# A change to a kernel

A Trainium2 kernel in Tile for eight cores. Each change is traced through the code before it is run; then its result is given, and at the end why.

## The inputs

From the reference program:

~~~python
kernel_name = 'mk_prb_d1_jaxref_r8_e2b032'
_drawn_inputs = setup_float32
def setup_float32(seed: int=0):
    np.random.seed(seed)
    _w = jnp.asarray
    def _L0_attn_setup():
        import jax, jax.numpy as jnp
        import numpy as np
        B, S, E, H, D = (4, 256, 128, 16, 64)
        def _large_negative_number(dtype):
            return jnp.asarray(-0.7 * jnp.finfo(dtype).max, dtype=dtype)
        key = jax.random.key(0)
        k1, k2, k3 = jax.random.split(key, 3)
        x = jax.random.normal(k1, (B, S, E), dtype=jnp.float32)
        qkv_w = jax.random.normal(k2, (E, H, 3 * D), dtype=jnp.float32) * (1.0 / np.sqrt(E))
        qkv_b = jnp.zeros((H, 3 * D), dtype=jnp.float32)
        out_w = jax.random.normal(k3, (H, D, E), dtype=jnp.float32) * (1.0 / np.sqrt(H * D))
        out_b = jnp.zeros((E,), dtype=jnp.float32)
        return {'x': x, 'qkv_w': qkv_w, 'qkv_b': qkv_b, 'out_w': out_w, 'out_b': out_b}
    _L0_attn_in = _L0_attn_setup()
    def _L0_ffn_setup():
        import jax, jax.numpy as jnp
        import numpy as np
        DIM = 128
        def _reference_tuple_inner(x, W_r, W_k, W_v, mu_r, mu_k):
            B, T, C = x.shape
            x_prev = jnp.concatenate([jnp.zeros((B, 1, C), x.dtype), x[:, :-1, :]], axis=1)
            xr = mu_r * x + (1.0 - mu_r) * x_prev
            xk = mu_k * x + (1.0 - mu_k) * x_prev
            r = jax.nn.sigmoid(jnp.einsum('btc,dc->btd', xr, W_r))
            k = jnp.einsum('btc,dc->btd', xk, W_k)
            k_act = jnp.square(jax.nn.relu(k))
            out = r * jnp.einsum('btc,dc->btd', k_act, W_v)
            new_state = x[:, -1, :]
            return (out, new_state)
        key = jax.random.key(0)
        ks = jax.random.split(key, 6)
        B, T, C = (8, 256, DIM)
        x = jax.random.normal(ks[0], (B, T, C), dtype=jnp.float32)
        s = 1.0 / np.sqrt(C)
        W_r = jax.random.uniform(ks[1], (C, C), jnp.float32, -s, s)
        W_k = jax.random.uniform(ks[2], (C, C), jnp.float32, -s, s)
        W_v = jax.random.uniform(ks[3], (C, C), jnp.float32, -s, s)
        mu_r = jax.random.uniform(ks[4], (C,), jnp.float32)
        mu_k = jax.random.uniform(ks[5], (C,), jnp.float32)
        return {'x': x, 'W_r': W_r, 'W_k': W_k, 'W_v': W_v, 'mu_r': mu_r, 'mu_k': mu_k}
    _L0_ffn_in = _L0_ffn_setup()
    _d = {'L0_attn_x': _L0_attn_in['x'], 'L0_attn_qkv_w': _L0_attn_in['qkv_w'], 'L0_attn_qkv_b': _L0_attn_in['qkv_b'], 'L0_attn_out_w': _L0_attn_in['out_w'], 'L0_attn_out_b': _L0_attn_in['out_b'], 'L0_ffn_W_r': _L0_ffn_in['W_r'], 'L0_ffn_W_k': _L0_ffn_in['W_k'], 'L0_ffn_W_v': _L0_ffn_in['W_v'], 'L0_ffn_mu_r': _L0_ffn_in['mu_r'], 'L0_ffn_mu_k': _L0_ffn_in['mu_k']}
    _x0 = _d['L0_attn_x']
    _d['L0_attn_x'] = jax.random.normal(jax.random.fold_in(jax.random.key(0), 1), (16, 256, 128), dtype=_x0.dtype)
    del _x0
    return _d
def setup_float32(seed=0):
    import zlib
    import numpy as np
    out = dict(_drawn_inputs(seed))
    spreads = {'L0_attn_qkv_b': (0.0, 0.1), 'L0_attn_out_b': (0.0, 0.1)}
    factors = {'L0_ffn_W_r': 3.264, 'L0_ffn_mu_r': 6.42}
    for name, (base, spread) in spreads.items():
        noise = np.random.default_rng([zlib.crc32(name.encode()), seed]).standard_normal(out[name].shape)
        drawn = base * np.exp(spread * noise) if base else spread * noise
        out[name] = jnp.asarray(drawn.astype(out[name].dtype))
    for name, factor in factors.items():
        out[name] = (out[name] * factor).astype(out[name].dtype)
    return out
def setup_inputs():
    return {k: jnp.asarray(v).astype(jnp.bfloat16) for k, v in setup_float32(0).items()}
~~~

## The kernel

This version passes the check below.

~~~python
from concourse import bass, mybir
from concourse.kernels.custom_comms.operand import get_peer_info
from concourse.libnrt import ArmIdentity
from concourse.masks import make_identity
BF = mybir.dt.bfloat16
F32 = mybir.dt.float32
I32 = mybir.dt.int32
ALU = mybir.AluOpType
ACT = mybir.ActivationFunctionType
ENG = mybir.EngineType
P = 128
def input_shard_spec():
    return {"L0_attn_x": (("core_a", "core_b", "hbm"), None, None)}
def kernel(tc, ins, outs):
    nc = tc.nc
    with tc.sbuf_pool(name="const", bufs=1) as cp:
        with (
            tc.sbuf_pool(name="work", bufs=2) as wp,
            tc.psum_pool(name="psum", bufs=1) as pp,
            tc.manual_schedule(engines={ENG.PE, ENG.Activation, ENG.DVE, ENG.Pool, ENG.SP}),
        ):
            st = body(tc, nc, ins, outs, cp, wp, pp)
        n = nc.values_load(st["n_ok"][0:1, 0:1], min_val=0, max_val=8 * 64 * P)
        with tc.If(n < 8 * 64 * P):
            exact_softmax(tc, nc, ins, outs[0], st)
def exact_softmax(tc, nc, ins, out, st):
    xnT, w_sb, ident = st["xnT"], st["w_sb"], st["ident"]
    with (
        tc.sbuf_pool(name="slow", bufs=1) as cp,
        tc.sbuf_pool(name="slow_work", bufs=2) as wp,
        tc.psum_pool(name="slow_psum", bufs=1) as pp,
    ):
        woh = cp.tile([64, 16, P], BF, name="woh")
        nc.sync.dma_start(out=woh[:], in_=ins["L0_attn_out_w"][:, :, :].rearrange("h d e -> d h e"))
        acc = cp.tile([P, 2, 256], F32, name="acc")
        for b in range(2):
            bps = pp.tile([P, 256], F32, name="bps", tag="big", bufs=2)
            st["base"](bps[:], b, True)
            nc.vector.tensor_tensor(acc[:, b, :], bps[:], st["ff"][b][:], ALU.add)
        with tc.For_i(0, 16) as h:
            qk = cp.tile([64, 2, 2, 256], BF, name="qk_s")
            for i in range(2):
                ps = pp.tile([64, 2, 256], F32, name="qk_sp", tag="big", bufs=2)
                nc.tensor.matmul(ps[:], w_sb[:, i, bass.ds(h, 1), :].rearrange("p h d -> p (h d)"), xnT[:, :, 1:257], start=True, stop=(i == 1))
                if i == 0:
                    nc.tensor.matmul(ps[:], st["qb"][:, bass.ds(h, 1), :].rearrange("p h d -> p (h d)"), st["ones"][:].rearrange("p (b q) -> p b q", b=2), start=False, stop=True)
                nc.scalar.copy(qk[:, i], ps[:])
            v = cp.tile([P, 4, 64], BF, name="v_s")
            vps = pp.tile([P, 4, 64], F32, name="v_sp", tag="big", bufs=2)
            for t in range(4):
                nc.tensor.matmul(vps[:, t, :], xnT[:, t // 2, 1 + t % 2 * P:1 + t % 2 * P + P], w_sb[:, 2, bass.ds(h, 1), :].rearrange("p h d -> p (h d)"), start=True, stop=True)
            nc.scalar.copy(v[:], vps[:])
            for b in range(2):
                aTh = wp.tile([64, 256], BF, name="aTh", tag="aTh")
                for t in range(2):
                    n = (t + 1) * P
                    lps = pp.tile([P, 256], F32, name="lps", tag="lps", bufs=2)
                    nc.tensor.matmul(lps[:, 0:n], qk[:, 0, b, t * P:t * P + P], qk[:, 1, b, 0:n], start=True, stop=True)
                    s = wp.tile([P, 256], F32, name="s", tag="s")
                    nc.vector.tensor_scalar(s[:, 0:n], lps[:, 0:n], 0.125, None, ALU.mult)
                    nc.gpsimd.affine_select(s[:, t * P:n], s[:, t * P:n], pattern=[[-1, P]], compare_op=ALU.is_ge, fill=-3e38, base=0, channel_multiplier=1)
                    m = wp.tile([P, 2], F32, name="m", tag="m")
                    nc.vector.tensor_reduce(m[:, 0:1], s[:, 0:n], mybir.AxisListType.X, ALU.max)
                    nc.vector.tensor_scalar(m[:, 1:2], m[:, 0:1], -1.0, None, ALU.mult)
                    pr = wp.tile([P, 256], BF, name="pr_s", tag="pr_s")
                    l = wp.tile([P, 2], F32, name="l", tag="l")
                    nc.scalar.activation(pr[:, 0:n], s[:, 0:n], ACT.Exp, bias=m[:, 1:2], accum_out=l[:, 0:1])
                    nc.vector.reciprocal(l[:, 1:2], l[:, 0:1])
                    ptp = pp.tile([P, 2, P], BF, name="ptp", tag="ptp", bufs=1)
                    for k in range(t + 1):
                        nc.tensor.transpose(ptp[:, k, :], pr[:, k * P:k * P + P], ident[:])
                    pT = wp.tile([P, 2, P], BF, name="pT", tag="pT")
                    nc.vector.tensor_copy(pT[:, 0:t + 1], ptp[:, 0:t + 1])
                    aps = pp.tile([P, 64], F32, name="aps", tag="aps", bufs=1)
                    for k in range(t + 1):
                        nc.tensor.matmul(aps[:], pT[:, k, :], v[:, 2 * b + k, :], start=(k == 0), stop=(k == t))
                    a = wp.tile([P, 64], BF, name="a_s", tag="a_s")
                    nc.vector.tensor_scalar(a[:], aps[:], l[:, 1:2], None, ALU.mult)
                    atp = pp.tile([64, P], BF, name="atp", tag="atp", bufs=1)
                    nc.tensor.transpose(atp[:], a[:], ident[:])
                    nc.vector.tensor_copy(aTh[:, t * P:t * P + P], atp[:])
                ops = pp.tile([P, 256], F32, name="ops", tag="ops", bufs=1)
                for c in range(2):
                    nc.tensor.matmul(ops[:, c * P:(c + 1) * P], aTh[:, c:256 + c - 1:2], woh[:, bass.ds(h, 1), :].rearrange("p h e -> p (h e)"), start=True, stop=True)
                nc.vector.tensor_tensor(acc[:, b, :], acc[:, b, :], ops[:], ALU.add)
        for b in range(2):
            nc.vector.tensor_copy(st["mine"][b][:], acc[:, b, :])
        every = st["every"]
        with tc.collective(replica_groups=[list(range(8))], shared_outs=[every[0][:], every[1][:]], sems=1) as cc:
            inc = 0
            for b in range(2):
                inc += cc.remote_dma_broadcast_einops(every[b][:], st["mine"][b][:], remote_sem=cc.sems[0], repeat="R p f -> S p R f")
            cc.wait_inc(cc.sems[0], inc, acquire=[every[0][:], every[1][:]])
        for b in range(2):
            nc.sync.dma_start(
                out=out[:, :, :].rearrange("(r two) (p c) e -> two p r (c e)", two=2, c=2)[b],
                in_=every[b][:],
            )
ORDER = """
vo st:0 sq:0 tb bp ln:0 fo wm:0 wm:0 wm:0 wm:0 wm:0 wm:0 wm:0 wm:0 bt lt:0 be lc:0 fw wm:0 wm:0 qp:0 kp:0 qm:1
qh:0 ke:0 vm:0:0:1 st:1 qe:1:A lg:0 ve:0:0:1:D vm:0:0:0 ex:0 sq:1 lg:1 ve:0:0:0:D ex:1 mk:0:G ln:1:D qm:4
mk:1:G qm:3 qe:4:D qm:2 vm:0:1:0 qe:3:D qe:2:A qm:5 lg:4 ve:0:1:0:A qe:5:D lg:2 ex:4 lt:1 fm lc:1:D qm:7 ex:2
fe:D qm:9 mk:4:G vm:1:0:0 qe:7:D qm:6 ve:1:0:0:A mk:2:G qe:9:D lg:3 lg:7 ex:3 cm qe:6:D qm:8 ex:7 mk:3:G ce
av:1 qe:8:D vm:0:1:1 xr qm:12 ve:0:1:1:A rc:1 lg:6 mk:7:G nm:1 lg:8 ex:6 qe:12:D qm:10 av:4 qm:11 qe:10:D ex:8
mk:6:G av:3 rc:4 lg:5 qe:11:A rc:3 nm:4 mk:8:G lg:10 nm:3 ex:5 av:0 qm:15 rc:0 av:6 nm:0 ex:10 fa:0 mk:5:G
rc:6 qe:15:D qm:13 kr:0:A mk:10:G lg:11 nm:6 th:0 lg:15 qe:13:D ex:11 ka:0:G tr:0 av:5 cp:0:D av:2 ex:15
vm:1:0:1 mk:11:G rc:5 rc:2 av:7 nm:5 ve:1:0:1:A lg:13 rc:7 mk:15:G nm:2 lg:12 ex:13 nm:7 vm:1:1:1 av:8 tr:1
ve:1:1:1:A rc:8 av:11 mk:13:G nm:8 lg:9 cp:1:A rc:11 fb:0 nm:11 tr:3 ex:9 ff:0 qm:14 tr:2 cp:3:D ex:12
vm:1:1:0 mk:9:G qe:14:D oi:0 cp:2:A ve:1:1:0:D op:0:0 mk:12:G op:0:1 op:0:2 op:0:3 av:13 fi:0 av:9 lg:14 rc:13
rc:9 bx:0 nm:13 av:10 ex:14 sx:0 av:12 nm:9 fa:1 rc:10 rc:12 nm:10 mk:14:G tr:4 nm:12 kr:1:A tr:5 cp:4:D th:1
av:14 cp:5:A ka:1:D tr:6 rc:14 av:15 nm:14 cp:6:A oi:1 rc:15 op:1:0 nm:15 ts:14 fb:1 ts:15 cs:14:D op:1:1 ff:1
cs:15:A op:1:2 og:14 og:15 fi:1 bx:1 sx:1
"""
def body(tc, nc, ins, outs, cp, wp, pp):
    x, qkv_w, qkv_b = ins["L0_attn_x"], ins["L0_attn_qkv_w"], ins["L0_attn_qkv_b"]
    out_w, out_b = ins["L0_attn_out_w"], ins["L0_attn_out_b"]
    W_r, W_k, W_v = ins["L0_ffn_W_r"], ins["L0_ffn_W_k"], ins["L0_ffn_W_v"]
    mu_r, mu_k = ins["L0_ffn_mu_r"], ins["L0_ffn_mu_k"]
    out = outs[0]
    x_sb = cp.tile([P, 2, 2, P], BF, name="x_sb")
    w_sb = cp.tile([P, 3, 16, 64], BF, name="w_sb")
    b8 = cp.tile([8, 2, 3, 64], BF, name="b8")
    bc = cp.tile([8, 3, 2, 64], BF, name="bc")
    ffw = cp.tile([P, 3, P], BF, name="ffw")
    qb = cp.tile([1, 16, 64], BF, name="qb")
    muB = cp.tile([P, 2, P], BF, name="muB")
    obr = cp.tile([1, P], BF, name="obr")
    wo = cp.tile([P, 8, P], BF, name="wo")
    def load_x(b):
        nc.sync.dma_start(out=x_sb[:, b], in_=x[b, :, :].rearrange("(c p) e -> p c e", c=2))
    def load_w(c, lo, hi):
        nc.sync.dma_start(out=w_sb[:, c, lo:hi, :], in_=qkv_w[:, lo:hi, 64 * c:64 * c + 64])
    load_x(0)
    load_w(0, 0, 4)
    load_w(1, 0, 4)
    nc.sync.dma_start(out=b8[:].rearrange("g two c d -> g (two c d)"), in_=qkv_b[:, :].rearrange("(g two) e -> g (two e)", two=2))
    nc.sync.dma_start(out=ffw[:, 0, :], in_=W_r[:, :])
    nc.sync.dma_start(out=ffw[:, 1, :], in_=W_k[:, :])
    load_w(2, 0, 8)
    load_x(1)
    nc.sync.dma_start(out=qb[:], in_=qkv_b[:, 0:64].unsqueeze(0))
    load_w(0, 4, 16)
    load_w(1, 4, 16)
    nc.sync.dma_start(out=ffw[:, 2, :], in_=W_v[:, :])
    load_w(2, 8, 16)
    nc.sync.dma_start(out=wo[:], in_=out_w[:, :, :].rearrange("(g two) d e -> (two d) g e", two=2))
    nc.sync.dma_start(out=obr[:], in_=out_b[:].unsqueeze(0))
    xp = cp.tile([P, 2, 2, P], BF, name="xp")
    nc.sync.dma_start(out=xp[:].rearrange("p b c e -> p b (c e)"), in_=x[:, :, :].rearrange("b (p c) e -> p b (c e)", c=2))
    nc.scalar.preload_act_table(ACT.Sqrt)
    wz = cp.tile([P, 512], BF, name="wz")
    nc.vector.memset(wz[:], 0.0)
    xnT = cp.tile([P, 2, 257], BF, name="xnT")
    nc.vector.memset(xnT[:, :, 0:1], 0.0)
    eps = cp.tile([P, 1], F32, name="eps")
    nc.vector.memset(eps[:], 1e-5)
    std2 = cp.tile([P, 2], F32, name="std2")
    mhalf = cp.tile([P, 2], F32, name="mhalf")
    nc.vector.memset(mhalf[:], -0.5)
    ident = cp.tile([P, P], BF, name="ident")
    make_identity(nc, ident[:])
    nc.gpsimd.dma_start(out=muB[:, 0, :], in_=mu_r[:].partition_broadcast(P))
    nc.gpsimd.dma_start(out=muB[:, 1, :], in_=mu_k[:].partition_broadcast(P))
    ones = cp.tile([1, 512], BF, name="ones")
    nc.vector.memset(ones[:], 1.0)
    tri = cp.tile([P, P], BF, name="tri")
    nc.gpsimd.memset(tri[:], 3.3e38)
    nc.gpsimd.affine_select(tri[:], tri[:], pattern=[[1, P]], compare_op=ALU.is_ge, fill=0.0, base=0, channel_multiplier=-1)
    v_sb = cp.tile([P, 4, 16, 65], BF, name="v_sb")
    def misc(name, shape, dt):
        return pp.tile(shape, dt, name=name, tag="m", bufs=4)
    stats = cp.tile([P, 4, 6], F32, name="stats")
    mv = cp.tile([P, 4, 2], F32, name="mv")
    std = cp.tile([P, 2], F32, name="std")
    rstd = cp.tile([P, 4], F32, name="rstd")
    xn = cp.tile([P, 4, P], BF, name="xn")
    T = {}
    ITEMS = []
    for item in ORDER.split():
        name, *args = item.split(":")
        ITEMS.append((name, [int(a) if a.isdigit() else a for a in args]))
    ENG_OF = {(name, args[0]): args[1] for name, args in ITEMS if name == "qe"}
    def wm(_):
        ps = pp.tile([P, 512], F32, name="warm", tag="m", bufs=4)
        nc.tensor.matmul(ps[:], wz[:, 0:P], wz[:], start=True, stop=True)
    def st(b):
        for c in range(2):
            nc.vector.bn_stats(stats[:, 2 * b + c, :], x_sb[:, b, c, :])
        for c in range(2):
            nc.vector.bn_aggr(mv[:, 2 * b + c, :], stats[:, 2 * b + c, :])
    def sq(b):
        v = mv[:, 2 * b:2 * b + 2, 1]
        if b == 0:
            nc.scalar.activation(std[:], v, ACT.Sqrt, bias=eps[:])
        else:
            nc.gpsimd.tensor_scalar(std2[:], v, 1e-5, None, ALU.add)
            nc.gpsimd.tensor_tensor(rstd[:, 2:4], std2[:], mhalf[:], ALU.pow)
    def tb():
        nc.scalar.preload_act_table(ACT.Exp)
    def ln(b, e="D"):
        eng = nc.vector if e == "D" else nc.gpsimd
        if b == 0:
            nc.vector.reciprocal(rstd[:, 0:2], std[:])
        for c in range(2):
            t = 2 * b + c
            eng.tensor_scalar(xn[:, t, :], x_sb[:, b, c, :], mv[:, t, 0:1], rstd[:, t:t + 1], ALU.subtract, ALU.mult)
    def lt(b):
        T["tp", b] = tp = misc("tp", [P, 256], BF)
        for c in range(2):
            nc.tensor.transpose(tp[:, c * P:(c + 1) * P], xn[:, 2 * b + c, :], ident[:])
    def copy(eng, o, i):
        if eng == "A":
            nc.scalar.copy(o, i)
        else:
            nc.vector.tensor_copy(o, i)
    def lc(b, eng="D"):
        copy(eng, xnT[:, b, 1:257], T["tp", b][:])
    sT = cp.tile([P, 3, 8], F32, name="sT")
    bv = cp.tile([P, 8], BF, name="bv")
    def bp():
        nc.gpsimd.tensor_copy(bc[:], b8[:].rearrange("g two c d -> g c two d"))
    def bt():
        T["bt"] = ps = misc("sT_ps", [P, 3, 8], BF)
        for c in range(3):
            nc.tensor.transpose(ps[:, c, :], bc[:, c].rearrange("g two d -> g (two d)"), ident[:8, :8])
    def be():
        nc.vector.tensor_copy(sT[:], T["bt"][:])
        nc.vector.tensor_copy(bv[:], T["bt"][:, 2, :])
    def vo():
        nc.gpsimd.memset(v_sb[:, :, :, 64:65], 1.0)
    def vm(b, c, t):
        T["v", b, c, t] = ps = misc("v_ps", [P, 512], F32)
        nc.tensor.matmul(ps[:], xnT[:, b, 1 + t * P:1 + (t + 1) * P], w_sb[:, 2, 8 * c:8 * c + 8, :], start=True, stop=True)
    def ve(b, c, t, eng):
        o, i = v_sb[:, 2 * b + t, 8 * c:8 * c + 8, 0:64], T["v", b, c, t][:].rearrange("p (h d) -> p h d", h=8)
        copy(eng, o, i)
    def qm(u):
        T["q", u] = ps = misc("qk_ps", [P, 2, 256], F32)
        if ENG_OF["qe", u] == "A":
            b, g = divmod(u, 8)
            nc.tensor.matmul(ps[:, 0, :], w_sb[:, 0, 2 * g:2 * g + 2, :].rearrange("p h d -> p (h d)"), xnT[:, b, 1:257], start=True, stop=False)
            nc.tensor.matmul(ps[:, 0, :], qb[:, 2 * g:2 * g + 2, :].rearrange("p h d -> p (h d)"), ones[:, 0:256], start=False, stop=True)
        else:
            proj(ps[:, 0, :], u, 0)
        proj(ps[:, 1, :], u, 1)
    def proj(o, u, i):
        b, g = divmod(u, 8)
        nc.tensor.matmul(o, w_sb[:, i, 2 * g:2 * g + 2, :].rearrange("p h d -> p (h d)"), xnT[:, b, 1:257], start=True, stop=True)
    def qp(u):
        T["qa", u] = ps = misc("qa_ps", [P, 256], F32)
        proj(ps[:], u, 0)
    def kp(u):
        T["ka_", u] = ps = misc("ka_ps", [P, 256], F32)
        proj(ps[:], u, 1)
    def qe(u, eng):
        t = wp.tile([P, 2, 256], BF, name="qk", tag="qk", bufs=6)
        T["qq", u], T["kk", u] = t[:, 0], t[:, 1]
        if eng == "A":
            nc.scalar.copy(t[:], T["q", u][:])
        else:
            nc.vector.tensor_tensor(t[:], T["q", u][:], sT[:, 0:2, u % 8].unsqueeze(2).to_broadcast([P, 2, 256]), ALU.add)
    def qh(u):
        t = wp.tile([P, 256], BF, name="qq", tag="qq", bufs=2)
        T["qq", u] = t[:]
        nc.vector.tensor_tensor(t[:], T["qa", u][:], sT[:, 0, u % 8:u % 8 + 1].to_broadcast([P, 256]), ALU.add)
    def ke(u):
        t = wp.tile([P, 256], BF, name="kk", tag="kk", bufs=2)
        T["kk", u] = t[:]
        nc.scalar.activation(t[:], T["ka_", u][:], ACT.Identity, bias=sT[:, 1, u % 8:u % 8 + 1])
    def lg(u):
        qq, kk = T["qq", u], T["kk", u]
        T["lg", u] = o = pp.tile([P, 2, 512], F32, name="lg", tag="lg", bufs=2)
        for lo, hi, ks in ((0, 256, 0), (256, 384, 128)):
            for j in range(2):
                r = slice(64 * j, 64 * j + 64)
                nc.tensor.matmul(o[:, j, lo:hi], kk[r, ks:ks + 128], qq[r, 256 - (hi - lo):256], start=True, stop=True)
    def ex(u):
        T["pr", u] = pr = wp.tile([P, 2, 384], BF, name="pr", tag="pr", bufs=6)
        nc.scalar.activation(pr[:], T["lg", u][:, :, 0:384], ACT.Exp, scale=0.125)
    def mk(u, eng):
        dv = T["pr", u][:].rearrange("p j (c q) -> p j c q", c=3)[:, :, 0:3:2, :]
        if eng == "G":
            nc.gpsimd.affine_select(dv, dv, pattern=[[0, 2], [0, 2], [1, 128]], compare_op=ALU.is_ge, fill=0.0, base=0, channel_multiplier=-1)
        else:
            nc.vector.tensor_tensor(dv, dv, tri[:].unsqueeze(1).unsqueeze(1).to_broadcast([P, 2, 2, P]), ALU.min)
    rl = cp.tile([P, 16, 2, 2, 1], F32, name="rl")
    def av(u):
        b, g = divmod(u, 8)
        pr = T["pr", u]
        T["av", u] = o = pp.tile([P, 2, 2, 65], F32, name="av", tag="m", bufs=4)
        for j in range(2):
            h = 2 * g + j
            nc.tensor.matmul(o[:, 0, j, :], pr[:, j, 0:128], v_sb[:, 2 * b, h, :], start=True, stop=True)
            nc.tensor.matmul(o[:, 1, j, :], pr[:, j, 128:256], v_sb[:, 2 * b, h, :], start=True, stop=False)
            nc.tensor.matmul(o[:, 1, j, :], pr[:, j, 256:384], v_sb[:, 2 * b + 1, h, :], start=False, stop=True)
    def rc(u):
        nc.vector.reciprocal(rl[:, u], T["av", u][:, :, :, 64:65])
    def nm(u):
        T["at", u] = at = wp.tile([P, 2, 2, 64], BF, name="at", tag="at", bufs=8)
        nc.vector.tensor_tensor(at[:], T["av", u][:, :, :, 0:64], rl[:, u].to_broadcast([P, 2, 2, 64]), ALU.mult)
    aT = [cp.tile([P, 8, 256], BF, name="aT%d" % b) for b in range(2)]
    def tr(p):
        T["tr", p] = tps = pp.tile([P, 2, 256], BF, name="tps", tag="m", bufs=4)
        for i in range(2):
            for c in range(2):
                nc.tensor.transpose(tps[:, i, c * P:(c + 1) * P], T["at", 2 * p + i][:, c].rearrange("p j d -> p (j d)"), ident[:])
    def cp_(p, eng):
        b, g = divmod(2 * p, 8)
        copy(eng, aT[b][:, g:g + 2, :], T["tr", p][:])
    def ts(u):
        T["ts", u] = tps = pp.tile([P, 256], BF, name="tps1", tag="m", bufs=4)
        for c in range(2):
            nc.tensor.transpose(tps[:, c * P:(c + 1) * P], T["at", u][:, c].rearrange("p j d -> p (j d)"), ident[:])
    def cs(u, eng):
        b, g = divmod(u, 8)
        copy(eng, aT[b][:, g, :], T["ts", u][:])
    om = cp.tile([P, 2, P], F32, name="om")
    wm4 = cp.tile([P, 4, P], BF, name="wm4")
    wT = cp.tile([P, 5, P], BF, name="wT")
    def fo():
        nc.gpsimd.tensor_scalar(om[:], muB[:], -1.0, 1.0, ALU.mult, ALU.add)
    def fw():
        nc.gpsimd.tensor_tensor(wm4[:, 0:2], ffw[:, 0:2], muB[:], ALU.mult)
        nc.gpsimd.tensor_tensor(wm4[:, 2:4], ffw[:, 0:2], om[:], ALU.mult)
    def fm():
        T["fm"] = ps = misc("fps", [P, 5, P], BF)
        for i in range(4):
            nc.tensor.transpose(ps[:, i, :], wm4[:, i, :], ident[:])
        nc.tensor.transpose(ps[:, 4, :], ffw[:, 2, :], ident[:])
    def fe(eng):
        copy(eng, wT[:], T["fm"][:])
    def fa(b):
        T["fa", b] = ps = misc("kr_ps", [P, 512], F32)
        nc.tensor.matmul(ps[:, 0:256], wT[:, 1, :], xnT[:, b, 1:257], start=True, stop=False)
        nc.tensor.matmul(ps[:, 0:256], wT[:, 3, :], xnT[:, b, 0:256], start=False, stop=True)
        for c in range(2):
            o = ps[:, 256 + c * P:256 + (c + 1) * P]
            nc.tensor.matmul(o, xnT[:, b, 1 + c:257 + c - 1:2], wT[:, 0, :], start=True, stop=False)
            nc.tensor.matmul(o, xnT[:, b, c:256 + c - 1:2], wT[:, 2, :], start=False, stop=True)
    def kr(b, eng):
        T["kr", b] = o = wp.tile([P, 256], BF, name="kr", tag="kr", bufs=2)
        if eng == "A":
            nc.scalar.activation(o[:], T["fa", b][:, 0:256], ACT.Relu, scale=0.7071067811865476)
        else:
            nc.vector.tensor_scalar(o[:], T["fa", b][:, 0:256], 0.7071067811865476, 0.0, ALU.mult, ALU.max)
    def th(b):
        T["th", b] = o = wp.tile([P, 256], F32, name="th", tag="th", bufs=2)
        nc.scalar.activation(o[:], T["fa", b][:, 256:512], ACT.Tanh, scale=0.5)
    def ka(b, eng):
        T["ka", b] = o = wp.tile([P, 256], BF, name="ka", tag="ka", bufs=2)
        (nc.gpsimd if eng == "G" else nc.vector).tensor_tensor(o[:], T["kr", b][:], T["kr", b][:], ALU.mult)
    def fb(b):
        T["fb", b] = ps = misc("vps", [P, 256], F32)
        for c in range(2):
            nc.tensor.matmul(ps[:, c * P:(c + 1) * P], T["ka", b][:, c:256 + c - 1:2], wT[:, 4, :], start=True, stop=True)
    def ff(b):
        T["ff", b] = f = cp.tile([P, 256], F32, name="f%d" % b)
        nc.vector.scalar_tensor_tensor(f[:], T["th", b][:], 1.0, T["fb", b][:], ALU.add, ALU.mult)
    crow = cp.tile([1, P], F32, name="crow")
    chl = cp.tile([1, 2, P], BF, name="chl")
    def cm():
        T["cm"] = ps = misc("cb_ps", [1, P], F32)
        for g in range(8):
            nc.tensor.matmul(ps[:], bv[:, g:g + 1], wo[:, g, :], start=(g == 0), stop=(g == 7))
    def ce():
        nc.vector.tensor_tensor(crow[:], T["cm"][:], obr[:], ALU.add)
    def xr():
        nc.gpsimd.tensor_copy(chl[:, 0], crow[:])
        nc.gpsimd.tensor_tensor(chl[:, 1], crow[:], chl[:, 0], ALU.subtract)
    def base(o, b, stop):
        nc.tensor.matmul(o, ident[:], xp[:, b].rearrange("p c e -> p (c e)"), start=True, stop=False, skip_group_check=True)
        for i in range(2):
            nc.tensor.matmul(o.rearrange("p (c e) -> p c e", c=2), ones[:, 0:P], chl[:, i:i + 1, :].to_broadcast([1, 2, P]), start=False, stop=(stop and i == 1), skip_group_check=True)
    every = [cp.tile([P, 8, 256], BF, name="every%d" % b) for b in range(2)]
    mine = [cp.tile([P, 256], BF, name="mine%d" % b) for b in range(2)]
    def og(u):
        b, g = divmod(u, 8)
        o = T["op", b]
        for c in range(2):
            nc.tensor.matmul(
                o[:, c * P:(c + 1) * P], aT[b][:, g, c:256 + c - 1:2], wo[:, g, :],
                start=False, stop=(g == 7), skip_group_check=True,
            )
    def oi(b):
        T["op", b] = misc("oacc", [P, 256], F32)
        base(T["op", b][:], b, False)
    def op(b, i):
        og(8 * b + 2 * i)
        og(8 * b + 2 * i + 1)
    def fi(b):
        nc.vector.tensor_tensor(mine[b][:], T["op", b][:], T["ff", b][:], ALU.add)
    oks = cp.tile([1, 8, 16], F32, name="oks")
    coll = tc.collective(replica_groups=[list(range(8))], shared_outs=[every[0][:], every[1][:], oks[:]], sems=3)
    cc = coll.__enter__()
    def bx(b):
        if b == 0:
            cc.remote_dma_broadcast_einops(every[0][:], mine[0][:], remote_sem=cc.sems[0], repeat="R p f -> S p R f")
            return
        place = {ArmIdentity(k, n=128).logical: ArmIdentity(k, n=128).pa for k in range(128)}
        for arm in tc.SwitchCoreId([ENG.Pool, ENG.SP], n=128):
            r = arm.logical % 8
            root = place[arm.logical - r]
            peer = get_peer_info(arm.pa, root)
            cc.remote_dma(
                every[1][:, r, :], mine[1][:], remote_sem=cc.sems[1],
                pid=peer.peer_pid, routing_id=peer.peer_routing_id, dma_engine_mask=peer.peer_dma_mask,
            )
            if r == 0:
                total = sum(bin(get_peer_info(place[arm.logical + i], root).peer_dma_mask).count("1") for i in range(8))
                cc.wait_inc(cc.sems[1], total, acquire=[every[1][:]])
                store(1)
    def sx(b):
        if b == 0:
            cc.wait_inc(cc.sems[0], 16, acquire=[every[0][:]])
            store(0)
    def store(b):
        nc.sync.dma_start(
            out=out[:, :, :].rearrange("(r two) (p c) e -> two p r (c e)", two=2, c=2)[b],
            in_=every[b][:],
        )
    def flags():
        lim = cp.tile([P, 64], F32, name="lim")
        ok = cp.tile([P, 64], BF, name="ok")
        okc = cp.tile([P, 1], BF, name="okc")
        mine_ok = cp.tile([1, 16], F32, name="mine_ok")
        n_ok = cp.tile([1, 1], I32, name="n_ok")
        r = rl[:].rearrange("p u c j o -> p (u c j o)")
        nc.vector.memset(okc[:], 1.0)
        nc.vector.tensor_scalar(lim[:], r, 1e30, None, ALU.is_lt)
        nc.vector.scalar_tensor_tensor(ok[:], r, 1e-30, lim[:], ALU.is_gt, ALU.mult)
        ps = misc("ok_ps", [1, 64], F32)
        nc.tensor.matmul(ps[:], okc[:], ok[:], start=True, stop=True)
        nc.vector.tensor_copy(mine_ok[:], ps[:].rearrange("o (a b) -> o a b", a=16)[:, :, 0])
        nc.vector.tensor_reduce(mine_ok[:, 0:1], ps[:], mybir.AxisListType.X, ALU.add)
        cc.remote_dma_broadcast_einops(oks[:], mine_ok[:], remote_sem=cc.sems[2], repeat="R p f -> S p R f")
        cc.wait_inc(cc.sems[2], 16, acquire=[oks[:]])
        n_f = cp.tile([1, 1], F32, name="n_f")
        nc.vector.tensor_reduce(n_f[:], oks[:, :, 0], mybir.AxisListType.X, ALU.add)
        nc.vector.tensor_copy(n_ok[:], n_f[:])
        return n_ok
    fns = dict(
        wm=wm, st=st, sq=sq, tb=tb, ln=ln, lt=lt, lc=lc, bp=bp, bt=bt, be=be, vo=vo, vm=vm, ve=ve, qm=qm, qp=qp, kp=kp, qe=qe, qh=qh, ke=ke, lg=lg, ex=ex,
        mk=mk, av=av, rc=rc, nm=nm, tr=tr, cp=cp_, fo=fo, fw=fw, ts=ts, cs=cs, og=og, bx=bx, sx=sx, fm=fm, fe=fe, fa=fa, kr=kr, th=th, ka=ka, fb=fb, ff=ff,
        cm=cm, ce=ce, xr=xr, oi=oi, op=op, fi=fi,
    )
    for name, args in ITEMS:
        fns[name](*args)
    n_ok = flags()
    coll.__exit__(None, None, None)
    return dict(n_ok=n_ok, xnT=xnT, w_sb=w_sb, qb=qb, ones=ones, ident=ident, ff=[T["ff", b] for b in range(2)], base=base, every=every, mine=mine)
~~~

## The check

Each version is built for the chip and then run in the instruction-level simulator with its race detector on. The run must end, and the outputs must be finite and agree with the reference within bounds. A version can fail by a data race, a semaphore race, a deadlock, NaN or inf, wrong values, a read of memory that it has not written, or a refusal by the build. The simulator fills memory that was never written with NaN and refuses most reads of bytes that still belong to an earlier tile. Tile gives a tile its slot at its first write; tiles of one tag take their slots in the order in which the code first writes them, while other ready work may be reordered; a deadlock over slots is found when the kernel is built. The race detector takes semaphore waits and drains, with what follows from them, as order. Queue order serves between TensorE's matmuls and transposes, except in the row-tile case below; on another engine it does not order a compute instruction's write after an earlier compute instruction's read, whatever the distance. It also counts as data races, when nothing orders them, two engines on one PSUM bank and 32-partition quadrant, reads included; two matmuls from different row tiles of one tiling mode into one bank and quadrant; and two Pool instructions in which different Q7 cores both read or both write the same 16 partitions, the cores being counted from each operand's start partition. A wait on an engine's compute instruction covers its earlier compute instructions. Most reads of SBUF or PSUM bytes last written under another tensor's name are refused, padding included.

## Change 1, to the kernel above

~~~diff
--- before.py
+++ after.py
@@ -34,9 +34,7 @@
         nc.sync.dma_start(out=woh[:], in_=ins["L0_attn_out_w"][:, :, :].rearrange("h d e -> d h e"))
         acc = cp.tile([P, 2, 256], F32, name="acc")
         for b in range(2):
-            bps = pp.tile([P, 256], F32, name="bps", tag="big", bufs=2)
-            st["base"](bps[:], b, True)
-            nc.vector.tensor_tensor(acc[:, b, :], bps[:], st["ff"][b][:], ALU.add)
+            nc.vector.tensor_copy(acc[:, b, :], st["fxs"][b][:])
         with tc.For_i(0, 16) as h:
             qk = cp.tile([64, 2, 2, 256], BF, name="qk_s")
             for i in range(2):
@@ -98,18 +96,18 @@
             )
 ORDER = """
 vo st:0 sq:0 tb bp ln:0 fo wm:0 wm:0 wm:0 wm:0 wm:0 wm:0 wm:0 wm:0 bt lt:0 be lc:0 fw wm:0 wm:0 qp:0 kp:0 qm:1
-qh:0 ke:0 vm:0:0:1 st:1 qe:1:A lg:0 ve:0:0:1:D vm:0:0:0 ex:0 sq:1 lg:1 ve:0:0:0:D ex:1 mk:0:G ln:1:D qm:4
-mk:1:G qm:3 qe:4:D qm:2 vm:0:1:0 qe:3:D qe:2:A qm:5 lg:4 ve:0:1:0:A qe:5:D lg:2 ex:4 lt:1 fm lc:1:D qm:7 ex:2
-fe:D qm:9 mk:4:G vm:1:0:0 qe:7:D qm:6 ve:1:0:0:A mk:2:G qe:9:D lg:3 lg:7 ex:3 cm qe:6:D qm:8 ex:7 mk:3:G ce
-av:1 qe:8:D vm:0:1:1 xr qm:12 ve:0:1:1:A rc:1 lg:6 mk:7:G nm:1 lg:8 ex:6 qe:12:D qm:10 av:4 qm:11 qe:10:D ex:8
-mk:6:G av:3 rc:4 lg:5 qe:11:A rc:3 nm:4 mk:8:G lg:10 nm:3 ex:5 av:0 qm:15 rc:0 av:6 nm:0 ex:10 fa:0 mk:5:G
-rc:6 qe:15:D qm:13 kr:0:A mk:10:G lg:11 nm:6 th:0 lg:15 qe:13:D ex:11 ka:0:G tr:0 av:5 cp:0:D av:2 ex:15
-vm:1:0:1 mk:11:G rc:5 rc:2 av:7 nm:5 ve:1:0:1:A lg:13 rc:7 mk:15:G nm:2 lg:12 ex:13 nm:7 vm:1:1:1 av:8 tr:1
-ve:1:1:1:A rc:8 av:11 mk:13:G nm:8 lg:9 cp:1:A rc:11 fb:0 nm:11 tr:3 ex:9 ff:0 qm:14 tr:2 cp:3:D ex:12
-vm:1:1:0 mk:9:G qe:14:D oi:0 cp:2:A ve:1:1:0:D op:0:0 mk:12:G op:0:1 op:0:2 op:0:3 av:13 fi:0 av:9 lg:14 rc:13
-rc:9 bx:0 nm:13 av:10 ex:14 sx:0 av:12 nm:9 fa:1 rc:10 rc:12 nm:10 mk:14:G tr:4 nm:12 kr:1:A tr:5 cp:4:D th:1
-av:14 cp:5:A ka:1:D tr:6 rc:14 av:15 nm:14 cp:6:A oi:1 rc:15 op:1:0 nm:15 ts:14 fb:1 ts:15 cs:14:D op:1:1 ff:1
-cs:15:A op:1:2 og:14 og:15 fi:1 bx:1 sx:1
+qh:0 ke:0 vm:0:0:0 st:1 qe:1:A lg:0 ve:0:0:0:D vm:0:0:1 ex:0 sq:1 lg:1 ve:0:0:1:D ex:1 mk:0:G ln:1:D qm:7
+mk:1:G qm:6 qe:7:D qm:3 qe:6:A qm:2 qe:3:D lg:7 lg:6 ex:7 qe:2:D lt:1 qm:5 vm:0:1:0 lc:1:D ex:6 qe:5:D av:0
+mk:7:G qm:10 ve:0:1:0:A lg:3 rc:0 qe:10:D mk:6:G lg:5 ex:3 qm:9 nm:0 cm qe:9:D ex:5 mk:3:G qm:4 vm:0:1:1 ce
+qe:4:D qm:11 xr ve:0:1:1:A vm:1:0:0 mk:5:D lg:2 ve:1:0:0:A qe:11:D lg:4 av:7 ex:2 fm rc:7 av:3 nm:7 fe:A qm:14
+mk:2:G rc:3 qm:8 nm:3 ex:4 qe:14:D av:1 av:2 qe:8:A lg:9 rc:1 rc:2 mk:4:G lg:11 nm:1 ex:9 av:5 nm:2 qm:15 rc:5
+fa:0 nm:5 ex:11 mk:9:G qe:15:D av:4 av:6 kr:0:A mk:11:G rc:4 lg:14 th:0 rc:6 nm:4 qm:12 ex:14 ka:0:G nm:6 tr:1
+qe:12:D tr:2 cp:1:A tr:0 mk:14:G cp:2:D lg:10 lg:12 cp:0:D ex:10 fb:0 tr:3 ff:0 op:0:0 ex:12 cp:3:D op:0:1
+mk:10:G op:0:2 fx:0:D op:0:3 mk:12:G vm:1:0:1 fi:0 vm:1:1:0 ve:1:0:1:D vm:1:1:1 bx:0 ve:1:1:0:A qm:13 sx:0
+lg:8 ve:1:1:1:A qe:13:D av:11 ex:8 av:10 rc:11 av:9 nm:11 lg:13 rc:10 rc:9 mk:8:G av:14 nm:10 ex:13 lg:15
+rc:14 nm:9 av:12 ex:15 nm:14 av:8 mk:13:G tr:5 rc:12 rc:8 fa:1 nm:12 cp:5:A mk:15:G nm:8 av:13 kr:1:A tr:4
+rc:13 th:1 av:15 nm:13 ka:1:G cp:4:A ts:14 rc:15 tr:6 nm:15 cs:14:A op:1:0 cp:6:D fb:1 ts:15 op:1:1 ff:1
+cs:15:A op:1:2 fx:1:D og:14 og:15 fi:1 bx:1 sx:1
 """
 def body(tc, nc, ins, outs, cp, wp, pp):
     x, qkv_w, qkv_b = ins["L0_attn_x"], ins["L0_attn_qkv_w"], ins["L0_attn_qkv_b"]
@@ -124,7 +122,7 @@
     ffw = cp.tile([P, 3, P], BF, name="ffw")
     qb = cp.tile([1, 16, 64], BF, name="qb")
     muB = cp.tile([P, 2, P], BF, name="muB")
-    obr = cp.tile([1, P], BF, name="obr")
+    obB = cp.tile([P, P], BF, name="obB")
     wo = cp.tile([P, 8, P], BF, name="wo")
     def load_x(b):
         nc.sync.dma_start(out=x_sb[:, b], in_=x[b, :, :].rearrange("(c p) e -> p c e", c=2))
@@ -144,7 +142,7 @@
     nc.sync.dma_start(out=ffw[:, 2, :], in_=W_v[:, :])
     load_w(2, 8, 16)
     nc.sync.dma_start(out=wo[:], in_=out_w[:, :, :].rearrange("(g two) d e -> (two d) g e", two=2))
-    nc.sync.dma_start(out=obr[:], in_=out_b[:].unsqueeze(0))
+    nc.sync.dma_start(out=obB[:], in_=out_b[:].partition_broadcast(P))
     xp = cp.tile([P, 2, 2, P], BF, name="xp")
     nc.sync.dma_start(out=xp[:].rearrange("p b c e -> p b (c e)"), in_=x[:, :, :].rearrange("b (p c) e -> p b (c e)", c=2))
     nc.scalar.preload_act_table(ACT.Sqrt)
@@ -253,7 +251,7 @@
         T["ka_", u] = ps = misc("ka_ps", [P, 256], F32)
         proj(ps[:], u, 1)
     def qe(u, eng):
-        t = wp.tile([P, 2, 256], BF, name="qk", tag="qk", bufs=6)
+        t = wp.tile([P, 2, 256], BF, name="qk", tag="qk", bufs=16)
         T["qq", u], T["kk", u] = t[:, 0], t[:, 1]
         if eng == "A":
             nc.scalar.copy(t[:], T["q", u][:])
@@ -275,7 +273,7 @@
                 r = slice(64 * j, 64 * j + 64)
                 nc.tensor.matmul(o[:, j, lo:hi], kk[r, ks:ks + 128], qq[r, 256 - (hi - lo):256], start=True, stop=True)
     def ex(u):
-        T["pr", u] = pr = wp.tile([P, 2, 384], BF, name="pr", tag="pr", bufs=6)
+        T["pr", u] = pr = wp.tile([P, 2, 384], BF, name="pr", tag="pr", bufs=16)
         nc.scalar.activation(pr[:], T["lg", u][:, :, 0:384], ACT.Exp, scale=0.125)
     def mk(u, eng):
         dv = T["pr", u][:].rearrange("p j (c q) -> p j c q", c=3)[:, :, 0:3:2, :]
@@ -296,7 +294,7 @@
     def rc(u):
         nc.vector.reciprocal(rl[:, u], T["av", u][:, :, :, 64:65])
     def nm(u):
-        T["at", u] = at = wp.tile([P, 2, 2, 64], BF, name="at", tag="at", bufs=8)
+        T["at", u] = at = wp.tile([P, 2, 2, 64], BF, name="at", tag="at", bufs=16)
         nc.vector.tensor_tensor(at[:], T["av", u][:, :, :, 0:64], rl[:, u].to_broadcast([P, 2, 2, 64]), ALU.mult)
     aT = [cp.tile([P, 8, 256], BF, name="aT%d" % b) for b in range(2)]
     def tr(p):
@@ -329,6 +327,8 @@
         nc.tensor.transpose(ps[:, 4, :], ffw[:, 2, :], ident[:])
     def fe(eng):
         copy(eng, wT[:], T["fm"][:])
+    fxs = [cp.tile([P, 256], F32, name="fx%d" % b) for b in range(2)]
+    xrs = cp.tile([P, 2, 2, P], F32, name="xrs")
     def fa(b):
         T["fa", b] = ps = misc("kr_ps", [P, 512], F32)
         nc.tensor.matmul(ps[:, 0:256], wT[:, 1, :], xnT[:, b, 1:257], start=True, stop=False)
@@ -354,23 +354,22 @@
         for c in range(2):
             nc.tensor.matmul(ps[:, c * P:(c + 1) * P], T["ka", b][:, c:256 + c - 1:2], wT[:, 4, :], start=True, stop=True)
     def ff(b):
-        T["ff", b] = f = cp.tile([P, 256], F32, name="f%d" % b)
+        T["ff", b] = f = wp.tile([P, 256], F32, name="f", tag="f", bufs=2)
         nc.vector.scalar_tensor_tensor(f[:], T["th", b][:], 1.0, T["fb", b][:], ALU.add, ALU.mult)
-    crow = cp.tile([1, P], F32, name="crow")
-    chl = cp.tile([1, 2, P], BF, name="chl")
+    def fx(b, eng):
+        (nc.gpsimd if eng == "G" else nc.vector).tensor_tensor(fxs[b][:], T["ff", b][:], xrs[:, b].rearrange("p c e -> p (c e)"), ALU.add)
+    cbB = cp.tile([P, P], F32, name="cbB")
     def cm():
-        T["cm"] = ps = misc("cb_ps", [1, P], F32)
+        T["cm"] = ps = misc("cb_ps", [P, P], F32)
         for g in range(8):
-            nc.tensor.matmul(ps[:], bv[:, g:g + 1], wo[:, g, :], start=(g == 0), stop=(g == 7))
+            nc.tensor.matmul(ps[:], bv[:, g:g + 1].to_broadcast([P, P]), wo[:, g, :], start=(g == 0), stop=(g == 7))
     def ce():
-        nc.vector.tensor_tensor(crow[:], T["cm"][:], obr[:], ALU.add)
+        nc.vector.tensor_tensor(cbB[:], T["cm"][:], obB[:], ALU.add)
     def xr():
-        nc.gpsimd.tensor_copy(chl[:, 0], crow[:])
-        nc.gpsimd.tensor_tensor(chl[:, 1], crow[:], chl[:, 0], ALU.subtract)
-    def base(o, b, stop):
-        nc.tensor.matmul(o, ident[:], xp[:, b].rearrange("p c e -> p (c e)"), start=True, stop=False, skip_group_check=True)
-        for i in range(2):
-            nc.tensor.matmul(o.rearrange("p (c e) -> p c e", c=2), ones[:, 0:P], chl[:, i:i + 1, :].to_broadcast([1, 2, P]), start=False, stop=(stop and i == 1), skip_group_check=True)
+        nc.gpsimd.tensor_tensor(
+            xrs[:].rearrange("p b c e -> p (b c) e"), xp[:].rearrange("p b c e -> p (b c) e"),
+            cbB[:].unsqueeze(1).to_broadcast([P, 4, P]), ALU.add,
+        )
     every = [cp.tile([P, 8, 256], BF, name="every%d" % b) for b in range(2)]
     mine = [cp.tile([P, 256], BF, name="mine%d" % b) for b in range(2)]
     def og(u):
@@ -379,16 +378,15 @@
         for c in range(2):
             nc.tensor.matmul(
                 o[:, c * P:(c + 1) * P], aT[b][:, g, c:256 + c - 1:2], wo[:, g, :],
-                start=False, stop=(g == 7), skip_group_check=True,
+                start=(g == 0 and c == 0), stop=(g == 7), skip_group_check=True,
             )
-    def oi(b):
-        T["op", b] = misc("oacc", [P, 256], F32)
-        base(T["op", b][:], b, False)
     def op(b, i):
+        if i == 0:
+            T["op", b] = misc("oacc", [P, 256], F32)
         og(8 * b + 2 * i)
         og(8 * b + 2 * i + 1)
     def fi(b):
-        nc.vector.tensor_tensor(mine[b][:], T["op", b][:], T["ff", b][:], ALU.add)
+        nc.vector.tensor_tensor(mine[b][:], T["op", b][:], fxs[b][:], ALU.add)
     oks = cp.tile([1, 8, 16], F32, name="oks")
     coll = tc.collective(replica_groups=[list(range(8))], shared_outs=[every[0][:], every[1][:], oks[:]], sems=3)
     cc = coll.__enter__()
@@ -440,11 +438,11 @@
         return n_ok
     fns = dict(
         wm=wm, st=st, sq=sq, tb=tb, ln=ln, lt=lt, lc=lc, bp=bp, bt=bt, be=be, vo=vo, vm=vm, ve=ve, qm=qm, qp=qp, kp=kp, qe=qe, qh=qh, ke=ke, lg=lg, ex=ex,
-        mk=mk, av=av, rc=rc, nm=nm, tr=tr, cp=cp_, fo=fo, fw=fw, ts=ts, cs=cs, og=og, bx=bx, sx=sx, fm=fm, fe=fe, fa=fa, kr=kr, th=th, ka=ka, fb=fb, ff=ff,
-        cm=cm, ce=ce, xr=xr, oi=oi, op=op, fi=fi,
+        mk=mk, av=av, rc=rc, nm=nm, tr=tr, cp=cp_, fo=fo, fw=fw, ts=ts, cs=cs, og=og, bx=bx, sx=sx, fm=fm, fe=fe, fa=fa, kr=kr, th=th, ka=ka, fb=fb, ff=ff, fx=fx,
+        cm=cm, ce=ce, xr=xr, op=op, fi=fi,
     )
     for name, args in ITEMS:
         fns[name](*args)
     n_ok = flags()
     coll.__exit__(None, None, None)
-    return dict(n_ok=n_ok, xnT=xnT, w_sb=w_sb, qb=qb, ones=ones, ident=ident, ff=[T["ff", b] for b in range(2)], base=base, every=every, mine=mine)
+    return dict(n_ok=n_ok, xnT=xnT, w_sb=w_sb, qb=qb, ones=ones, ident=ident, fxs=fxs, every=every, mine=mine)
~~~

### Trace

1. The hunks in order.
- `exact_softmax`: `acc[:, b, :]` now comes from `st["fxs"][b]`; the `bps` PSUM tile and `base` call go.
- `ORDER`: a new item sequence, with no `oi`, new `fx:0:D` and `fx:1:D`, and `mk:5:D`, `fe:A`, `ka:1:G`.
- `obr [1,P]` becomes `obB [P,P]`, loaded by an SP DMA with `partition_broadcast`.
- Tags `qk` 6→16, `pr` 6→16, `at` 8→16 slots.
- New const tiles `fxs` (2 × 1 KiB), `xrs` (2 KiB), `cbB` (512 B); `f` moves to `wp`, tag "f", 2 slots.
- `cm` writes `[P,P]` with a broadcast stationary operand; `ce` and `xr` are rewritten; `base`, `crow`, `chl` go.
- `og` gets `start=(g == 0 and c == 0)`; `oi` goes and `op` allocates `oacc` at `i == 0`; `fi` adds `fxs[b]`.
- `fns` and the returned dict follow.

2. Names. `base`, `chl`, `crow`, `obr` have no remaining reader: `ce` reads `obB`, `xr` reads `cbB` and `xp`, and the slow path reads `st["fxs"]`, which is returned. `ones`, `qb`, `ident` are still returned and used there. `ENG_OF` needs each `qm` number among the `qe` items: 1, 7, 6, 3, 2, 5, 10, 9, 4, 11, 14, 8, 15, 12, 13. All fifteen are present, and u=0 goes by `qp`/`kp`. No KeyError.

3. Tag "m", 4 slots: does any allocation precede, in `ORDER`, a reader of the tile four places back? Under the manual order that could be a cycle. After eight `wm`: 9 bt, 10 tp0, 11–12 wm, 13 qa0, 14 ka0, 15 q1, 16 v000, 17 v001, 18 q7, 19 q6, 20 q3, 21 q2, 22 tp1, 23 q5, 24 v010, 25 av0.
- 17 needs `qh:0`, 18 `ke:0`, 19 `qe:1`, 20 `ve:0:0:0`, 21 `ve:0:0:1`, 22 `qe:7`, 23 `qe:6`, 24 `qe:3`, 25 `qe:2`. Each stands earlier.
- 26 q10 (needs `lc:1`), 27 q9 (`qe:5`), 28 cm (`ve:0:1:0`), 29 q4 (`nm:0`, just before `cm`), 30 v011 (`qe:10`), 31 q11 (`qe:9`), 32 v100 (`ce`), 33 av7 (`qe:4`), 34 fm (`ve:0:1:1`), 35 av3 (`qe:11`), 36 q14 (`ve:1:0:0`). All earlier.

4. The middle of the same tag: 37 q8 (`nm:7`), 38 av1 (`fe:A`), 39 av2 (`nm:3`), 40 av5 (`qe:14`), 41 q15 (`qe:8`), 42 fa0 (`nm:1`), 43 av4 (`nm:2`), 44 av6 (`nm:5`, just after `fa:0`), 45 q12 (`qe:15`), 46 tr1 (`kr:0`, `th:0`), 47 tr2 (`nm:4`), 48 tr0 (`nm:6`), 49 fb0 (`qe:12`), 50 tr3 (`cp:1`), 51 oacc0 (`cp:2`), 52 v101 (`cp:0`), 53 v110 (`ff:0`), 54 v111 (`cp:3`), 55 q13 (`fi:0`). All earlier.

5. The end: 56 av11 (`ve:1:0:1`), 57 av10 (`ve:1:1:0`), 58 av9 (`ve:1:1:1`), 59 av14 (`qe:13`), 60 av12 (`nm:11`), 61 av8 (`nm:10`), 62 tr5 (`nm:9`), 63 fa1 (`nm:14`), 64 av13 (`nm:12`), 65 tr4 (`nm:8`), 66 av15 (`cp:5`), 67 ts14 (`kr:1`, `th:1`), 68 tr6 (`nm:13`), 69 oacc1 (`cp:4`), 70 fb1 (`nm:15`), 71 ts15 (`cs:14`), 72 ok_ps (`cp:6`). Every wait points backwards, so this tag closes without a cycle.

6. Tag "lg", 2 slots, written 0, 1, 7, 6, 3, 5, 2, 4, 9, 11, 14, 10, 12, 8, 13, 15. `lg:7` follows `ex:0`, `lg:6` `ex:1`, `lg:3` `ex:7`, `lg:5` `ex:6`, `lg:2` `ex:3`, `lg:4` `ex:5`, `lg:9` `ex:2`, `lg:11` `ex:4`, `lg:14` `ex:9`, `lg:10` `ex:11`, `lg:12` `ex:14`, `lg:8` `ex:10`, `lg:13` `ex:12`, `lg:15` `ex:8`. `qk` takes 15 tiles of 16, `pr` and `at` 16 of 16: no reuse.

7. Data before use. Does `av:7` (heads 14, 15) come before its values? `ve:0:1:0` and `ve:0:1:1` both stand before it. `av:11` follows `ve:1:0:0` and `ve:1:0:1`; `av:14` follows `ve:1:1:0` and `ve:1:1:1`. Each `av` follows its `mk` (`mk:5:D` before `av:5`, `mk:13:G` before `av:13`). `tr:1` follows `nm:2` and `nm:3`; `tr:0` `nm:0` and `nm:1`; `tr:4` `nm:8` and `nm:9`. `op:0:3` follows `cp:3`, `op:1:2` `cp:6`, `og:15` `cs:15`. `fx:0` follows `ff:0` and `xr`; `fa:0` follows `fe:A`. `qm:10`, the first use of `xnT[:, 1]`, follows `lc:1`.

8. `mk:5:D` is the first read of `tri`. Pool writes it with `memset(tri[:], 3.3e38)` and `affine_select(... [[1, P]] ... channel_multiplier=-1)`, keeping q ≥ p, the same test as the Pool branch. 3.3e38 is finite in bf16. `min(exp, 0)` is 0 and `min(exp, 3.3e38)` leaves the exponential. `dv` covers blocks 0 and 2, the two diagonal blocks. Both inputs start at partition 0, so the different-quadrant hang that the Trainium skill's VectorE page describes cannot apply. This mask is right.

9. `og`: with `oi` gone, do columns 128–255 of `oacc` accumulate onto stale bytes? For g=0, c=0, `start` is true: the Trainium skill's PSUM page says such a matmul clears the written bits of the whole 2 KiB bank in the quadrants written, here all four as M=128. Next, c=1 has `start=False` and finds clear bits, so it overwrites. g=1 to 7 add on both halves. TensorE matmuls run in program order, and no other tile shares the bank. `op:b:0` is first in both batches. The sum begins correctly.

10. `cm`: `bv[:, g:g + 1].to_broadcast([P, P])` is stationary with column step 0. The Trainium skill's TensorE page bounds the step for fast weight load at -1,023 to 1,024, which includes 0. K=128, M=128, N=128; 512 B per partition fits one bank. Every output row becomes the same sum over g, the former single row repeated. `be` writes `bv` before it, and the `wo` DMA is tracked.

11. `ce` has one PSUM input (`T["cm"]`) and one SBUF input (`obB`): legal. `xr` on Pool touches only SBUF, viewing `xp` as `[P,4,P]` and `cbB` as a broadcast; both come from tracked writers. The `obB` DMA repeats only its source and keeps the dtype, so SP may issue it.

12. Values. `xp[p,b,c,e]` is token 2p+c; `ff` columns come from `ka[:, c:256+c-1:2]`, token 2p+c too; `og` takes `aT` at the same stride. `fxs` is ff + x + bias and `fi` adds the projection: the same total as before, with the bias now in fp32. The slow path starts `acc` from that sum and adds only head outputs, so nothing is counted twice.

13. Engines and memory. `fe:A` reads bf16 PSUM on ScalarE, allowed at element alignment. `ka:1:G` has SBUF operands only. `f` has two tiles in two slots. SBUF grows about 34 KiB from the three tags; const near 50 KiB plus `wp` near 57 KiB stays far below 208 KiB. PSUM is 4 banks of "m" plus 4 of "lg".

14. Exchange. `bx:0` still follows `fi:0` and `sx:0` follows `bx:0`, with sems[0] waited to 16; `bx:1` and `flags` are unchanged. Later Pool items do not feed a peer's `bx:0`, and each core sends before it waits. SP issued all input loads before `sx:0`.

15. Weighing. No wait points forward, no slot is overcommitted, and every new read has an earlier writer. The riskiest new access is the c=1 matmul onto `oacc` without `start`; `start=(g == 0 and c == 0)` closes it by clearing the whole bank just before. The remaining doubt is the builder's acceptance of the step-0 stationary operand. The forecast is a pass.

Verdict before the run: it passes the check (chance of passing: 88 in 100).

### Result

The version passed the check.

## Why change 1 passed

A near version deadlocked:

~~~text
concourse.bass_interp.DeadlockException: Deadlock detected!
Tile pr_405 (needed by I-406, InstActivation from kernel.py::279) is waiting for a slot of tag 'pr' (without tag= or offset=, a tile's tag is its name) of pool 'work' (bufs=6); all of that tag's slots are held by pr_249, pr_260, pr_318, pr_351, pr_366, pr_393.
If the tiles on a line above must be live at the same time, raise bufs= for their tag or give some of them another tag.
Core 0, ins I-418, InstTensorCopy from kernel.py::213 deadlocked waiting for instruction I-406, InstActivation from kernel.py::279 to start in instruction I-418
[cut]
~~~

From that version to this one (the hunks that bear on the fault; 10 others are left out):

~~~diff
--- before.py
+++ after.py
@@ -99,16 +97,16 @@
 ORDER = """
 vo st:0 sq:0 tb bp ln:0 fo wm:0 wm:0 wm:0 wm:0 wm:0 wm:0 wm:0 wm:0 bt lt:0 be lc:0 fw wm:0 wm:0 qp:0 kp:0 qm:1
-qh:0 ke:0 vm:0:0:1 st:1 qe:1:A lg:0 ve:0:0:1:D vm:0:0:0 ex:0 sq:1 lg:1 ve:0:0:0:A mk:0:D ex:1 ln:1:D qm:6 qm:3
-qe:6:D mk:1:G qm:7 qe:3:A vm:0:1:0 qe:7:D lg:6 ve:0:1:0:A lg:3 lt:1 ex:3 qm:2 cm qe:2:D lc:1:A mk:3:G qm:5
-ex:6 ce vm:1:0:0 qe:5:D qm:14 xr ve:1:0:0:A av:3 qe:14:D mk:6:G lg:7 lg:5 ex:7 fm rc:3 nm:3 qm:12 fe:D ex:5
-qm:15 mk:7:G vm:1:0:1 qe:12:D qm:9 ve:1:0:1:A mk:5:G qe:15:D lg:2 lg:12 ex:2 qm:10 qe:9:D qm:4 vm:0:1:1 ex:12
-qe:10:D mk:2:G lg:15 qm:11 ve:0:1:1:A qe:4:D mk:12:G fa:0 ex:15 qe:11:D av:7 av:6 kr:0:A rc:7 mk:15:G lg:4
-nm:7 th:0 lg:11 ex:4 rc:6 av:5 ka:0:G nm:6 av:2 qm:8 rc:5 ex:11 rc:2 nm:5 mk:4:G fb:0 nm:2 lg:9 qe:8:A ff:0
-qm:13 mk:11:G tr:1 ex:9 qe:13:D av:4 av:0 cp:1:A rc:4 lg:10 rc:0 mk:9:G nm:4 vm:1:1:0 ex:10 nm:0 av:1 tr:2
-rc:1 av:9 ve:1:1:0:A nm:1 mk:10:G lg:13 rc:9 cp:2:A lg:8 nm:9 tr:0 ex:13 av:10 cp:0:D tr:3 vm:1:1:1 rc:10 ex:8
-cp:3:D mk:13:G oi:0 ve:1:1:1:D op:0:0 mk:8:G op:0:1 nm:10 op:0:2 op:0:3 av:12 fi:0 av:8 lg:14 rc:12 rc:8 bx:0
-nm:12 av:13 ex:14 sx:0 av:11 nm:8 fa:1 rc:13 rc:11 nm:13 mk:14:G tr:4 nm:11 kr:1:A tr:6 cp:4:D th:1 av:14
-cp:6:A ka:1:D tr:5 rc:14 av:15 nm:14 cp:5:A oi:1 rc:15 ts:14 nm:15 op:1:0 cs:14:D fb:1 ts:15 op:1:1 ff:1
-cs:15:A op:1:2 og:14 og:15 fi:1 bx:1 sx:1
+qh:0 ke:0 vm:0:0:0 st:1 qe:1:A lg:0 ve:0:0:0:D vm:0:0:1 ex:0 sq:1 lg:1 ve:0:0:1:D ex:1 mk:0:G ln:1:D qm:7
+mk:1:G qm:6 qe:7:D qm:3 qe:6:A qm:2 qe:3:D lg:7 lg:6 ex:7 qe:2:D lt:1 qm:5 vm:0:1:0 lc:1:D ex:6 qe:5:D av:0
+mk:7:G qm:10 ve:0:1:0:A lg:3 rc:0 qe:10:D mk:6:G lg:5 ex:3 qm:9 nm:0 cm qe:9:D ex:5 mk:3:G qm:4 vm:0:1:1 ce
+qe:4:D qm:11 xr ve:0:1:1:A vm:1:0:0 mk:5:D lg:2 ve:1:0:0:A qe:11:D lg:4 av:7 ex:2 fm rc:7 av:3 nm:7 fe:A qm:14
+mk:2:G rc:3 qm:8 nm:3 ex:4 qe:14:D av:1 av:2 qe:8:A lg:9 rc:1 rc:2 mk:4:G lg:11 nm:1 ex:9 av:5 nm:2 qm:15 rc:5
+fa:0 nm:5 ex:11 mk:9:G qe:15:D av:4 av:6 kr:0:A mk:11:G rc:4 lg:14 th:0 rc:6 nm:4 qm:12 ex:14 ka:0:G nm:6 tr:1
+qe:12:D tr:2 cp:1:A tr:0 mk:14:G cp:2:D lg:10 lg:12 cp:0:D ex:10 fb:0 tr:3 ff:0 op:0:0 ex:12 cp:3:D op:0:1
+mk:10:G op:0:2 fx:0:D op:0:3 mk:12:G vm:1:0:1 fi:0 vm:1:1:0 ve:1:0:1:D vm:1:1:1 bx:0 ve:1:1:0:A qm:13 sx:0
+lg:8 ve:1:1:1:A qe:13:D av:11 ex:8 av:10 rc:11 av:9 nm:11 lg:13 rc:10 rc:9 mk:8:G av:14 nm:10 ex:13 lg:15
+rc:14 nm:9 av:12 ex:15 nm:14 av:8 mk:13:G tr:5 rc:12 rc:8 fa:1 nm:12 cp:5:A mk:15:G nm:8 av:13 kr:1:A tr:4
+rc:13 th:1 av:15 nm:13 ka:1:G cp:4:A ts:14 rc:15 tr:6 nm:15 cs:14:A op:1:0 cp:6:D fb:1 ts:15 op:1:1 ff:1
+cs:15:A op:1:2 fx:1:D og:14 og:15 fi:1 bx:1 sx:1
 """
 def body(tc, nc, ins, outs, cp, wp, pp):
@@ -276,5 +274,5 @@
                 nc.tensor.matmul(o[:, j, lo:hi], kk[r, ks:ks + 128], qq[r, 256 - (hi - lo):256], start=True, stop=True)
     def ex(u):
-        T["pr", u] = pr = wp.tile([P, 2, 384], BF, name="pr", tag="pr", bufs=6)
+        T["pr", u] = pr = wp.tile([P, 2, 384], BF, name="pr", tag="pr", bufs=16)
         nc.scalar.activation(pr[:], T["lg", u][:, :, 0:384], ACT.Exp, scale=0.125)
     def mk(u, eng):
~~~

The change rewrites `ORDER`, and under the manual schedule of all five engines an engine runs its items in that written order. A tile's first write waits until the slot it reuses is free, so the rule, shown by the message, is that every reader of the old tile must stand early enough in the order.

The near version broke it on tag `pr` with 6 slots. Its order has exponentials 0, 1, 3, 6, 7, 5, then `ex:2`, and in that stretch the only `av` is `av:3`; `av:0` comes far later. With one slot freed by `av:3`, six tiles (0, 1, 6, 7, 5, 2) stay held. The next one, `ex:12`, needs a seventh place, while `av:7`, the next reader to free one, reads values that `ve:0:1:1:A` copies on ScalarE only after `ex:12`; that copy is the I-418 that waits for I-406. That fits the message: six `pr` tiles hold all slots, and an `InstActivation` cannot start. The unit numbers are not printed, but counting one id per tile and per instruction through the near version's `ORDER` puts `ex:5`, `ex:2` and `ex:12` at 366, 393 and 405.

Here `bufs=16` on `pr` gives each of the 16 units its own slot, so `ex` never waits for one. `qk` has 15 tiles and `at` 16, each in 16 slots. The `m` and `lg` tags still rotate, and each wait there points at an earlier item. In `oacc`, `start=(g == 0 and c == 0)` replaces the start that `base` gave.

The trace in hindsight. Steps 3 to 6 decided it: the `m` and `lg` slots were rotated by hand and `pr`, `qk` and `at` counted against 16 slots, which is what the near version's deadlock turned on. Rechecked against `ORDER`: 15 `qk` tiles, 16 `pr`, 16 `at`; the `m` sequence ends with `ok_ps` as number 72. Growth is 10 KiB for `qk`, 15 KiB for `pr` and 4 KiB for `at`, 29 KiB, so step 13's "about 34 KiB from the three tags" is false. Step 14's "SP issued all input loads" is also false as written: `mu_r` and `mu_k` are loaded by `nc.gpsimd.dma_start`, which changes nothing in the result. The pass settles the open doubt about the step-0 stationary operand in `cm` for the build and simulator only; a chip was not run.

To carry over. When a manually scheduled order is rewritten, walk each rotating tag through the new order and check that the readers of the tile to be replaced come before the write that takes its slot, or that the tag has a slot for every tile.
